# A change to a kernel

A Trainium2 kernel in Tile for eight cores. Each change is traced through the code before it is run; then its result is given, and at the end why.

## The inputs

From the reference program:

~~~python
kernel_name = 'mk_seq_postln_d1_jaxref_r4_1e0df5'
~~~

The reference program's inputs, by name, type and shape, before any split over the cores:

~~~text
L0_attn_x: bfloat16 [16, 1024, 256]
L0_attn_Wi: bfloat16 [256, 256]
L0_attn_bi: bfloat16 [256]
L0_attn_Wg: bfloat16 [256, 256]
L0_attn_bg: bfloat16 [256]
L0_attn_Wo: bfloat16 [256, 256]
L0_attn_bo: bfloat16 [256]
L0_ffn_sim_matrix: bfloat16 [256, 8]
L0_ffn_gates: bfloat16 [8]
L0_ffn_q_proj: bfloat16 [8, 256, 128]
L0_ffn_k_proj: bfloat16 [8, 256, 128]
L0_ffn_v_proj: bfloat16 [8, 256, 128]
L0_ffn_o_proj: bfloat16 [8, 128, 256]
~~~

## The kernel

This version passes the check below.

~~~python
import math
from concourse import mybir, bass
from concourse.libnrt import (
    PhysicalAddress,
    get_dma_mask_from_physical,
    logical_to_physical_core_id,
)
F32 = mybir.dt.float32
BF = mybir.dt.bfloat16
AF = mybir.ActivationFunctionType
ALU = mybir.AluOpType
AX = mybir.AxisListType
NS = 2
NT = 8
C = 256
E = 8
D = 128
GRP = 4
NEG = -1e30
def input_shard_spec():
    return {"L0_attn_x": (("core_a", "core_b", "hbm"), None, None)}
def kernel(tc, ins, outs):
    nc = tc.nc
    out = outs[0]
    x_in = ins["L0_attn_x"]
    with (
        tc.sbuf_pool(name="const", bufs=1) as cp,
        tc.sbuf_pool(name="work", bufs=2) as wp,
        tc.psum_pool(name="ps", bufs=6) as pp,
        tc.psum_pool(name="psm", bufs=2) as pm,
        tc.tile_pool(name="dram", bufs=4, space=bass.MemoryType.DRAM) as dp,
    ):
        _body(tc, nc, ins, x_in, out, cp, wp, pp, pm, dp)
class Streams:
    LAT = 130.0
    HOLD = {"DVE": 300.0, "ACT": 150.0, "POOL": 300.0, "SP": 300.0}
    def __init__(self, slots):
        self.slots = {k: [0.0] * n for k, n in slots.items()}
        self.keys = {}
        self.items = []
        self.free = {}
        self.end = 0.0
        self.cur = None
        self.urgent = None
    def add(self, gen, ready=0.0):
        self.items.append([gen, ready, None])
    def spawn(self, gen):
        self.items.insert(self.items.index(self.cur) + 1, [gen, self.end, None])
    def hold(self, eng):
        if self.urgent not in self.keys:
            return self.HOLD.get(eng, 50.0) * 3
        return self.HOLD.get(eng, 50.0)
    def rel(self, kind, n=1):
        self.slots[kind] += [self.end] * n
    def put(self, key):
        self.keys[key] = self.end
    def spawn_low(self, gen):
        self.items.append([gen, self.end, None])
    def _advance(self, it):
        self.cur = it
        it[2] = next(it[0], None)
        if it[2] is None:
            self.items.remove(it)
    def run(self):
        while self.items:
            best = {}
            for it in list(self.items):
                if it[2] is None:
                    self.end = it[1]
                    self._advance(it)
                while it[2] is not None and it[2][0] == "need" and it[2][1] in self.keys:
                    it[1] = max(it[1], self.keys[it[2][1]])
                    self.end = it[1]
                    self._advance(it)
                if it[2] is None or it[2][0] == "need":
                    continue
                _, eng, dur, acq, lat = it[2]
                t = max(self.free.get(eng, 0.0), it[1])
                if acq is not None:
                    kind, n = acq
                    av = sorted(self.slots[kind])
                    if len(av) < n:
                        continue
                    t = max(t, av[n - 1])
                if eng not in best or eng == "-" and t < best[eng][0] or t < best[eng][0] - self.hold(eng) or t + dur < best[eng][0]:
                    best[eng] = (t, it)
            if not best:
                assert not self.items, "no stream can go on"
                return
            t, it = min(best.values(), key=lambda v: v[0])
            _, eng, dur, acq, lat = it[2]
            if acq is not None:
                kind, n = acq
                self.slots[kind] = sorted(self.slots[kind])[n:]
            if eng != "-":
                self.free[eng] = t + dur
            self.end = it[1] = t + dur + lat
            self._advance(it)
def op(eng, dur, acq=None, lat=Streams.LAT):
    if eng == "-":
        lat = 0.0
    return ("op", eng, dur, acq, lat)
def mm(cols, acq=None, lat=Streams.LAT):
    return op("PE", cols * 0.52, acq, lat)
def need(key):
    return ("need", key)
def _body(tc, nc, ins, x_in, out, cp, wp, pp, pm, dp):
    V, S, G, P = nc.vector, nc.scalar, nc.gpsimd, nc.tensor
    def ps(shape, dt=F32):
        return pp.tile(shape, dt, name="ps")
    ident = cp.tile([128, 128], BF, name="ident")
    G.memset(ident[:], 0.0)
    G.affine_select(out=ident[:], in_=ident[:], compare_op=ALU.not_equal, fill=1.0, base=0,
                    pattern=[[-1, 128]], channel_multiplier=1)
    x_tok = [cp.tile([128, NT, C], BF, name=f"x_tok{s}") for s in range(NS)]
    wnat = {}
    for n in ("Wi", "Wg", "Wo"):
        wnat[n] = cp.tile([128, 2, C], BF, name=f"nat{n}")
    def load_x(s, g):
        nc.sync.dma_start(
            out=x_tok[s][:, g * 4:(g + 1) * 4, :],
            in_=x_in[s, g * 512:(g + 1) * 512, :].rearrange("(i p) c -> p i c", p=128),
        )
    load_x(0, 0)
    sim = cp.tile([128, 2, E], BF, name="sim")
    nc.scalar.dma_start(out=sim[:], in_=ins["L0_ffn_sim_matrix"].rearrange("(k p) e -> p k e", p=128))
    for n in ("Wg", "Wi", "Wo"):
        nc.scalar.dma_start(out=wnat[n][:], in_=ins[f"L0_attn_{n}"].rearrange("(k p) d -> p k d", p=128))
    brow = cp.tile([6, 128], BF, name="brow")
    for j, n in enumerate(("bi", "bg", "bo")):
        nc.sync.dma_start(out=brow[2 * j:2 * j + 2, :], in_=ins[f"L0_attn_{n}"].rearrange("(k p) -> k p", p=128))
    load_x(0, 1)
    bo_pad = cp.tile([128, C], BF, name="bo_pad")
    G.memset(bo_pad[:], 0.0)
    nc.sync.dma_start(out=bo_pad[0:1, :], in_=ins["L0_attn_bo"].rearrange("(o c) -> o c", o=1))
    gt = cp.tile([128, E], BF, name="gt")
    nc.sync.dma_start(out=gt[:], in_=ins["L0_ffn_gates"].rearrange("(o e) -> o e", o=1).to_broadcast([128, E]))
    load_x(1, 0)
    wqkv = cp.tile([128, E, 2, 3, D], BF, name="wqkv")
    o_sb = cp.tile([128, E, C], BF, name="o_sb")
    def load_w(j, n):
        for k in range(2):
            nc.sync.dma_start(
                out=wqkv[:, :, k, j, :],
                in_=ins[f"L0_ffn_{n}_proj"][:, k * 128:(k + 1) * 128, :].rearrange("e p d -> p e d"),
            )
    load_w(0, "q")
    load_x(1, 1)
    load_w(1, "k")
    load_w(2, "v")
    nc.sync.dma_start(out=o_sb[:], in_=ins["L0_ffn_o_proj"].rearrange("e p c -> p e c"))
    zer = cp.tile([128, 128], BF, name="zer")
    V.memset(zer[:], 0.0)
    p_z = ps([128, 512])
    for _ in range(7):
        P.matmul(p_z[:], zer[:], zer[:].unsqueeze(1).to_broadcast([128, 4, 128]), start=True, stop=True)
    warm = cp.tile([128, 1], F32, name="warm")
    V.memset(warm[:], 0.0)
    S.activation(warm[:], warm[:], AF.Tanh)
    ones = cp.tile([128, 128], BF, name="ones")
    V.memset(ones[:], 1.0)
    onesf = cp.tile([128, 128], F32, name="onesf")
    V.memset(onesf[:], 1.0)
    mqk = cp.tile([128, 128], BF, name="mqk")
    V.memset(mqk[:], 0.0)
    tri8 = cp.tile([128, E, E], F32, name="tri8")
    V.memset(tri8[:], 1.0)
    nhalf = cp.tile([128, 8], F32, name="nhalf")
    V.memset(nhalf[:], -0.5)
    phalf = cp.tile([128, 8], F32, name="phalf")
    V.memset(phalf[:], 0.5)
    G.affine_select(out=tri8[:], in_=tri8[:], compare_op=ALU.is_gt, fill=0.0, base=0,
                    pattern=[[1, E], [-1, E]], channel_multiplier=0)
    G.affine_select(out=mqk[:], in_=mqk[:], compare_op=ALU.is_ge, fill=NEG, base=0,
                    pattern=[[-1, 128]], channel_multiplier=1)
    wT = {n: cp.tile([128, 2, C], BF, name=f"T{n}") for n in wnat}
    bcol = cp.tile([128, 6], F32, name="bcol")
    bgh = cp.tile([128, 2], F32, name="bgh")
    sgat = cp.tile([128, E], F32, name="sgat")
    simf = cp.tile([128, 2, E], F32, name="simf")
    sq = cp.tile([128, 2, E], F32, name="sq")
    nrm = cp.tile([128, E], F32, name="nrm")
    sn = cp.tile([128, 2, E], F32, name="sn")
    mean = cp.tile([128, E], F32, name="mean")
    sn16 = cp.tile([128, 2, 2, E], BF, name="sn16")
    gmat = cp.tile([128, 2, E], F32, name="gmat")
    g16 = cp.tile([128, 2, 2, E], BF, name="g16")
    bobc = cp.tile([128, 2, 128], BF, name="bobc")
    cst = cp.tile([128, E], F32, name="cst")
    run = Streams({"ps": 6, "A": 3, "yr": 3, "H": 2, "G0": 2, "G1": 2, "T": 8, "pr": 3, "PT": 3, "aoe": 3, "xm": 2, "mbc": 2, "wbc": 3})
    run.urgent = ("xm", 0, 0, 0)
    rel, put, spawn, spawn_low = run.rel, run.put, run.spawn, run.spawn_low
    def weights():
        def one(n):
            yield mm(512, ("ps", 1))
            p_t = ps([128, 2, C], BF)
            for k in range(2):
                for e in range(2):
                    P.transpose(p_t[:, k, e * 128:(e + 1) * 128], wnat[n][:, e, k * 128:(k + 1) * 128], ident[:])
            yield op("DVE", 335)
            V.tensor_copy(wT[n][:], p_t[:])
            rel("ps")
            put(n)
        def bias():
            yield op("PE", 100, ("ps", 1))
            p_b = ps([128, 6], BF)
            P.transpose(p_b[:], brow[:], ident[:6, :6])
            yield op("DVE", 80)
            V.tensor_copy(bcol[:], p_b[:])
            rel("ps")
            yield op("DVE", 80)
            V.tensor_scalar(bgh[:], bcol[:, 2:4], 0.5, None, op0=ALU.mult)
            put("bias")
        run.add(one("Wg"), 3400)
        run.add(prep(), 3600)
        run.add(stage1(0, 0), 3450)
        run.add(bias(), 3800)
        run.add(one("Wi"), 3900)
        run.add(one("Wo"), 5200)
    def prep():
        yield op("DVE", 80)
        V.tensor_copy(simf[:], sim[:])
        yield op("DVE", 90)
        V.tensor_tensor(sq[:], simf[:], simf[:], ALU.mult)
        yield op("PE", 150, ("ps", 1))
        p_n = ps([128, E])
        for k in range(2):
            P.matmul(p_n[:], onesf[:], sq[:, k, :], start=k == 0, stop=k == 1)
        yield op("DVE", 80)
        V.tensor_copy(nrm[:], p_n[:])
        rel("ps")
        yield op("POOL", 1620)
        G.tensor_tensor(nrm[:], nrm[:], phalf[:], ALU.pow)
        yield op("DVE", 80)
        V.tensor_scalar(nrm[:], nrm[:], 1e-12, None, op0=ALU.max)
        yield op("DVE", 120)
        V.reciprocal(nrm[:], nrm[:])
        yield op("DVE", 90)
        V.tensor_tensor(sn[:], simf[:], nrm[:].unsqueeze(1).to_broadcast([128, 2, E]), ALU.mult)
        yield op("PE", 150, ("ps", 1))
        p_m = ps([128, E])
        for k in range(2):
            P.matmul(p_m[:], onesf[:], sn[:, k, :], start=k == 0, stop=k == 1)
        yield op("DVE", 80)
        V.tensor_scalar(mean[:], p_m[:], 1.0 / C, None, op0=ALU.mult)
        rel("ps")
        yield op("DVE", 90)
        V.tensor_tensor(sn[:], sn[:], mean[:].unsqueeze(1).to_broadcast([128, 2, E]), ALU.subtract)
        yield op("DVE", 90)
        V.tensor_copy(sn16[:, :, 0, :], sn[:])
        yield op("DVE", 90)
        V.tensor_tensor(sn16[:, :, 1, :], sn[:], sn16[:, :, 0, :], ALU.subtract)
        yield need("bias")
        yield op("DVE", 330)
        for k in range(2):
            V.tensor_scalar(bobc[:, k, :], ones[:], bcol[:, 4 + k:5 + k], None, op0=ALU.mult)
        yield op("PE", 400, ("ps", 1))
        p_g = ps([128, 3, 2, E])
        for hh in range(2):
            for k in range(2):
                P.matmul(p_g[:, hh], wnat["Wo"][:, k, hh * 128:(hh + 1) * 128], sn16[:, k, :, :], start=k == 0, stop=k == 1)
        for k in range(2):
            P.matmul(p_g[:, 2], bobc[:, k, :], sn16[:, k, :, :], start=k == 0, stop=k == 1)
        yield op("DVE", 160)
        V.tensor_copy(gmat[:], p_g[:, 0:2, 0, :])
        V.tensor_copy(cst[:], p_g[:, 2, 0, :])
        yield op("DVE", 170)
        V.tensor_tensor(gmat[:], gmat[:], p_g[:, 0:2, 1, :], ALU.add)
        V.tensor_tensor(cst[:], cst[:], p_g[:, 2, 1, :], ALU.add)
        rel("ps")
        yield op("DVE", 80)
        V.tensor_copy(g16[:, :, 0, :], gmat[:])
        yield op("DVE", 90)
        V.tensor_tensor(g16[:, :, 1, :], gmat[:], g16[:, :, 0, :], ALU.subtract)
        put("prep")
        yield op("ACT", 100)
        S.activation(sgat[:], gt[:], AF.Tanh, scale=0.5)
        yield op("DVE", 80)
        V.tensor_scalar(sgat[:], sgat[:], 0.5, 0.5, op0=ALU.mult, op1=ALU.add)
        put("sgat")
    x1 = [cp.tile([128, NT, C], BF, name=f"x1_{s}") for s in range(NS)]
    qT = [cp.tile([128, 1024], BF, name=f"qT{s}") for s in range(NS)]
    kT = [cp.tile([128, 1024], BF, name=f"kT{s}") for s in range(NS)]
    vv = [cp.tile([128, NT, D], BF, name=f"vv{s}") for s in range(NS)]
    VMIN = 1e-24 * 1e-5 / C
    scale = 1.0 / math.sqrt(D)
    carry = [cp.tile([128, 2], F32, name=f"carry{s}") for s in range(NS)]
    m_bc = {}
    w_bc = {}
    xm_t = {}
    def stage1(s, g):
        yield op("-", 0, ("A", 1))
        yield op("-", 0, ("H", 1))
        yield mm(1024, ("ps", 1))
        p_t = ps([128, 2, 512], BF)
        xT = wp.tile([128, 2, 512], BF, name="xT")
        for k in range(2):
            for i in range(4):
                P.transpose(p_t[:, k, i * 128:(i + 1) * 128], x_tok[s][:, g * 4 + i, k * 128:(k + 1) * 128], ident[:])
        yield op("ACT", 480)
        S.copy(xT[:, 0, :], p_t[:, 0, :])
        yield op("ACT", 480)
        S.copy(xT[:, 1, :], p_t[:, 1, :])
        rel("ps")
        first = (s, g) == (0, 0)
        hF = wp.tile([128, 2, 512], F32, name="hF")
        hB = wp.tile([128, 2, 512], BF, name="hB")
        hL = wp.tile([128, 2, 512], BF, name="hL")
        pu = {}
        def inp(e):
            yield need("Wi")
            yield mm(1024, ("ps", 1))
            p_u = ps([128, 512])
            for k in range(2):
                P.matmul(p_u[:], wT["Wi"][:, k, e * 128:(e + 1) * 128], xT[:, k, :], start=k == 0, stop=k == 1)
            pu[e] = p_u
            put(("u", s, g, e))
        def gate(e):
            yield op("-", 0, (f"G{e}", 1))
            om = wp.tile([128, 512], F32, name=f"om{e}")
            th = wp.tile([128, 512], F32, name=f"th{e}")
            yield need("Wg")
            yield need("bias")
            yield mm(1024, ("ps", 1))
            p_g = ps([128, 512])
            for k in range(2):
                P.matmul(p_g[:], wT["Wg"][:, k, e * 128:(e + 1) * 128], xT[:, k, :], start=k == 0, stop=k == 1)
            yield op("ACT", 570)
            S.activation(th[:], p_g[:], AF.Tanh, bias=bgh[:, e:e + 1], scale=0.5)
            rel("ps")
            yield need(("u", s, g, e))
            p_u = pu[e]
            yield op("POOL", 577)
            G.tensor_scalar(om[:], th[:], -0.5, 0.5, op0=ALU.mult, op1=ALU.add)
            if first:
                yield op("DVE", 663)
                V.scalar_tensor_tensor(om[:], p_u[:], bcol[:, e:e + 1], om[:], op0=ALU.add, op1=ALU.mult)
            else:
                ub = wp.tile([128, 512], F32, name="ub", bufs=1)
                yield op("ACT", 560)
                S.activation(ub[:], p_u[:], AF.Identity, bias=bcol[:, e:e + 1])
                yield op("POOL", 1110)
                G.tensor_tensor(om[:], ub[:], om[:], ALU.mult)
            rel("ps")
            yield op("DVE" if first else "POOL", 335 if first else 577, lat=0)
            (V if first else G).tensor_scalar(th[:], th[:], 0.5, 0.5, op0=ALU.mult, op1=ALU.add)
            if g == 1:
                yield need(("h", s, 0, e))
            yield op("DVE", 1120)
            init = 0.0 if g == 0 else carry[s][:, e:e + 1]
            V.tensor_tensor_scan(hF[:, e, :], th[:], om[:], init, ALU.mult, ALU.add)
            rel(f"G{e}")
            put(("hs", s, g, e))
            if g == 0:
                yield op("POOL", 95)
                G.tensor_copy(carry[s][:, e:e + 1], hF[:, e, 511:512])
            put(("h", s, g, e))
            yield op("ACT", 520)
            S.copy(hB[:, e, :], hF[:, e, :])
            put(("hB", s, g, e))
            if e == 0 or not first:
                yield op("POOL", 1105)
                G.tensor_tensor(hL[:, e, :], hF[:, e, :], hB[:, e, :], ALU.subtract)
            else:
                yield op("DVE", 620)
                V.tensor_tensor(hL[:, e, :], hF[:, e, :], hB[:, e, :], ALU.subtract)
            put(("hL", s, g, e))
        spawn(inp(1))
        spawn(inp(0))
        spawn(gate(1))
        spawn(gate(0))
        yield need(("hs", s, g, 0))
        yield mm(2048, ("ps", 2))
        ys = []
        for j in range(2):
            p_y = ps([128, 2, C])
            ys.append(p_y)
            P.matmul(p_y[:], ones[:], bo_pad[:].unsqueeze(1).to_broadcast([128, 2, C]), start=True, stop=False)
            P.matmul(p_y[:], ident[:], x_tok[s][:, g * 4 + 2 * j:g * 4 + 2 * j + 2, :], start=False, stop=False)
            if j == 0:
                yield op("PE", 0)
        mv = wp.tile([128, 4, 2], F32, name="mv1", bufs=3)
        st = wp.tile([128, 4, 6], F32, name="st1", bufs=3)
        for k in range(2):
            yield need(("hB", s, g, k))
            if k == 0:
                yield need("Wo")
            yield mm(1024)
            for i in range(4):
                P.matmul(ys[i // 2][:, i % 2, :], hB[:, k, i * 128:(i + 1) * 128], wT["Wo"][:, k, :],
                         start=False, stop=k == 1 and i % 2 == 1)
        def logits():
            yield need("prep")
            yield need(("hL", s, g, 0))
            yield need(("hL", s, g, 1))
            yield op("PE", 900, ("ps", 1))
            p_l = ps([128, 4, 2, E])
            for i in range(4):
                tt = slice(i * 128, (i + 1) * 128)
                for k in range(2):
                    P.matmul(p_l[:, i, :, :], xT[:, k, tt], sn16[:, k, :, :], start=k == 0, stop=False)
                for k in range(2):
                    P.matmul(p_l[:, i, :, :], hB[:, k, tt], g16[:, k, :, :], start=False, stop=False)
                for k in range(2):
                    P.matmul(p_l[:, i, 0, :], hL[:, k, tt], g16[:, k, 0, :], start=False, stop=k == 1)
            L = wp.tile([128, 4, E], F32, name="L", bufs=3)
            yield op("DVE", 100)
            V.tensor_tensor(L[:], p_l[:, :, 1, :], cst[:].unsqueeze(1).to_broadcast([128, 4, E]), ALU.add)
            yield op("DVE", 100)
            V.tensor_tensor(L[:], p_l[:, :, 0, :], L[:], ALU.add)
            rel("ps")
            rel("H")
            Ls[s, g] = L
            put(("L", s, g))
        spawn(logits())
        for i in range(4):
            yield op("DVE", 331, lat=130 if i == 3 else 0)
            V.bn_stats(st[:, i, :], ys[i // 2][:, i % 2, :])
        yield op("DVE", 300)
        for i in range(4):
            V.bn_aggr(mv[:, i, :], st[:, i, :])
        sv = wp.tile([128, 4], F32, name="sv", bufs=3)
        yield op("POOL", 1130)
        G.tensor_scalar(sv[:], mv[:, :, 1], VMIN, None, op0=ALU.max)
        G.tensor_tensor(sv[:], sv[:], nhalf[:, :4], ALU.pow)
        def norm():
            rstd = wp.tile([128, 4], F32, name="rstd", bufs=3)
            nmr = wp.tile([128, 4], F32, name="nmr", bufs=3)
            yield op("POOL", 1320)
            G.tensor_scalar(rstd[:], mv[:, :, 1], 1e-5, None, op0=ALU.add)
            G.tensor_scalar(nmr[:], mv[:, :, 0], -1.0, None, op0=ALU.mult)
            G.tensor_tensor(rstd[:], rstd[:], nhalf[:, :4], ALU.pow)
            G.tensor_tensor(nmr[:], nmr[:], rstd[:], ALU.mult)
            for i in range(4):
                yield op("ACT", 451)
                S.activation(x1[s][:, g * 4 + i, :], ys[i // 2][:, i % 2, :], AF.Identity,
                             bias=nmr[:, i:i + 1], scale=rstd[:, i:i + 1])
                if i % 2:
                    rel("ps")
            put(("x1", s, g))
        spawn(norm())
        yield need(("L", s, g))
        yield need("sgat")
        L = Ls[s, g]
        yield op("DVE", 110)
        V.scalar_tensor_tensor(L[:], L[:], 1.0 / math.sqrt(C), sv[:].unsqueeze(2).to_broadcast([128, 4, E]),
                               op0=ALU.mult, op1=ALU.mult)
        yield op("DVE", 110)
        V.tensor_tensor(L[:], L[:], sgat[:].unsqueeze(1).to_broadcast([128, 4, E]), ALU.subtract)
        df = wp.tile([128, 4, E, E], F32, name="df", bufs=1)
        eq = wp.tile([128, 4, E, E], F32, name="eq", bufs=1)
        rank = wp.tile([128, 4, E], F32, name="rank")
        m0 = wp.tile([128, 4, E], F32, name="m0")
        cnt = wp.tile([128, 4], F32, name="cnt")
        two = wp.tile([128, 4], F32, name="two")
        mask = wp.tile([128, E, 4], BF, name="mask", bufs=3)
        mask_ie = mask[:].rearrange("p e i -> p i e")
        yield op("DVE", 420)
        V.tensor_tensor(df[:], L[:].unsqueeze(2).to_broadcast([128, 4, E, E]),
                        L[:].unsqueeze(3).to_broadcast([128, 4, E, E]), ALU.subtract)
        V.tensor_scalar(m0[:], L[:], 0.0, None, op0=ALU.is_gt)
        yield op("DVE", 1500)
        V.scalar_tensor_tensor(eq[:], df[:], 0.0, tri8[:].unsqueeze(1).to_broadcast([128, 4, E, E]),
                               op0=ALU.is_equal, op1=ALU.mult)
        V.tensor_reduce(cnt[:], m0[:], AX.X, ALU.add)
        V.scalar_tensor_tensor(eq[:], df[:], 0.0, eq[:], op0=ALU.is_gt, op1=ALU.add)
        V.tensor_scalar(two[:], cnt[:], 0.0, 2.0, op0=ALU.is_equal, op1=ALU.mult)
        V.tensor_reduce(rank[:], eq[:], AX.X, ALU.add)
        V.tensor_tensor(cnt[:], cnt[:], two[:], ALU.add)
        yield op("DVE", 110)
        V.tensor_tensor(mask_ie, rank[:], cnt[:].unsqueeze(2).to_broadcast([128, 4, E]), ALU.is_lt)
        masks[s, g] = mask
        put(("mask", s, g))
        if (s, g) != (0, 0):
            m_bc[s, g] = yield from spread(mask, "m", 2, ("mbc", 1))
            put(("bc", s, g))
        def weigh():
            rl = wp.tile([128, 4, E], F32, name="rl")
            mx = wp.tile([128, 4], F32, name="mx")
            ex = wp.tile([128, 4, E], F32, name="ex")
            sm = wp.tile([128, 4], F32, name="sm")
            wgt = wp.tile([128, E, 4], BF, name="wgt")
            yield op("DVE", 100)
            V.tensor_scalar(rl[:], L[:], 0.0, None, op0=ALU.max)
            yield op("DVE", 100)
            V.tensor_reduce(mx[:], rl[:], AX.X, ALU.max)
            yield op("DVE", 100)
            V.tensor_tensor(rl[:], rl[:], mx[:].unsqueeze(2).to_broadcast([128, 4, E]), ALU.subtract)
            yield op("ACT", 120)
            S.activation(ex[:], rl[:], AF.Exp)
            yield op("DVE", 100)
            V.tensor_tensor(ex[:], ex[:], mask_ie, ALU.mult)
            yield op("DVE", 100)
            V.tensor_reduce(sm[:], ex[:], AX.X, ALU.add)
            yield op("DVE", 100)
            V.reciprocal(sm[:], sm[:])
            yield op("DVE", 100)
            V.tensor_tensor(wgt[:].rearrange("p e i -> p i e"), ex[:],
                            sm[:].unsqueeze(2).to_broadcast([128, 4, E]), ALU.mult)
            w_bc[s, g] = yield from spread(wgt, "w", 3, ("wbc", 1))
            put(("w", s, g))
            rel("A")
        spawn(weigh())
    def spread(t, name, bufs, acq):
        yield op("PE", 150, ("ps", 1))
        p_m = ps([32, 128], BF)
        P.transpose(p_m[:], t[:].rearrange("p e i -> p (e i)"), ident[:])
        rows = wp.tile([32, 128], BF, name=f"rows_{name}")
        yield op("DVE", 131)
        V.tensor_copy(rows[:], p_m[:])
        rel("ps")
        scr = dp.tile([32, 128], BF, name=f"scr_{name}")
        yield op("SP", 600, lat=2600)
        nc.sync.dma_start(out=scr[:], in_=rows[:])
        yield op("SP", 600, acq, lat=1000)
        bc = wp.tile([128, E, 512], BF, name=f"bc_{name}", bufs=bufs)
        for h in range(2):
            if h:
                yield op("SP", 600, lat=3000)
            nc.sync.dma_start(out=bc[:, h * 4:(h + 1) * 4, :].rearrange("p e t -> p (e t)"),
                              in_=scr[h * 16:(h + 1) * 16, :].rearrange("(o r) t -> o (r t)", o=1).to_broadcast([128, E * 256]))
        return bc
    def masked(s, g):
        yield need(("x1", s, g))
        yield op("-", 0, ("xm", 1))
        yield mm(1024, ("ps", 1))
        p_t = ps([128, 2, 512], BF)
        x1T = wp.tile([128, 2, 512], BF, name="x1T", bufs=1)
        for k in range(2):
            for i in range(4):
                P.transpose(p_t[:, k, i * 128:(i + 1) * 128], x1[s][:, g * 4 + i, k * 128:(k + 1) * 128], ident[:])
        yield op("ACT", 480)
        S.copy(x1T[:, 0, :], p_t[:, 0, :])
        yield op("ACT", 480)
        S.copy(x1T[:, 1, :], p_t[:, 1, :])
        rel("ps")
        xm = wp.tile([128, E, 2, 512], BF, name="xm")
        xm_t[s, g] = xm
        if (s, g) == (0, 0):
            yield need(("mask", s, g))
            yield op("-", 0, ("mbc", 1))
            bc = wp.tile([128, E, 512], BF, name="bc_m")
            mask = masks[s, g]
            def one(e):
                yield mm(512, ("ps", 1))
                p_b = ps([128, 512])
                for i in range(4):
                    P.matmul(p_b[:, i * 128:(i + 1) * 128], mask[:, e, i:i + 1].to_broadcast([128, 128]), ident[:],
                             start=True, stop=True)
                yield op("ACT", 480)
                S.copy(bc[:, e, :], p_b[:])
                rel("ps")
                yield op("DVE", 602)
                V.tensor_tensor(xm[:, e, :, :], x1T[:], bc[:, e, :].unsqueeze(1).to_broadcast([128, 2, 512]), ALU.mult)
                put(("xm", s, g, e))
                if e == E - 1:
                    rel("mbc")
            for e in reversed(range(E)):
                spawn(one(e))
        else:
            yield need(("bc", s, g))
            def part(es, eng, dur, t):
                for e in es:
                    yield op(eng, dur, lat=0)
                    t.tensor_tensor(xm[:, e, :, :], x1T[:], m_bc[s, g][:, e, :].unsqueeze(1).to_broadcast([128, 2, 512]), ALU.mult)
                    put(("xm", s, g, e))
                put(("xmd", s, g, eng))
            spawn(part((0, 1, 2, 4, 5, 6), "DVE", 602, V))
            spawn(part((3, 7), "POOL", 2200, G))
            yield need(("xmd", s, g, "POOL"))
            yield need(("xmd", s, g, "DVE"))
            yield op("-", 0)
            rel("mbc")
    def moe():
        for s in range(NS):
            for g in range(2):
                yield need(("xm", s, g, 0))
                xm = xm_t[s, g]
                for j, dst in ((0, qT), (1, kT)):
                    p_q = pm.tile([128, 512], F32, name="psm")
                    for e in range(E):
                        yield need(("xm", s, g, e))
                        for k in range(2):
                            yield mm(512, lat=0)
                            P.matmul(p_q[:], wqkv[:, e, k, j, :], xm[:, e, k, :], start=e + k == 0, stop=e + k == E)
                    run.end += Streams.LAT
                    spawn(evac(dst[s][:, g * 512:(g + 1) * 512], p_q[:], ("qk", s, g, j), scale if j == 0 else 1.0))
                p_v = pm.tile([128, 4, D], F32, name="psm")
                for i in range(4):
                    for e in range(E):
                        if e % 2 == 0:
                            yield mm(512, lat=0)
                        for k in range(2):
                            P.matmul(p_v[:, i, :], xm[:, e, k, i * 128:(i + 1) * 128], wqkv[:, e, k, 2, :],
                                     start=e + k == 0, stop=e + k == E)
                rel("xm")
                run.end += Streams.LAT
                spawn(evac(vv[s][:, g * 4:(g + 1) * 4, :], p_v[:], ("moe", s, g)))
    def evac(dst, src, key=None, mul=1.0):
        yield op("ACT", 480)
        S.activation(dst, src, AF.Copy, scale=mul)
        if key is not None:
            put(key)
    def attn_tile(c, s, qi, i_c):
        yield need(("qk", s, qi // 4, 0))
        yield need(("qk", s, qi // 4, 1))
        yield op("-", 0, ("T", 1))
        if i_c == 0:
            ots[c] = wp.tile([128, chunks[c][2], C], BF, name=f"ot{chunks[c][2]}", bufs=2 if chunks[c][2] > 1 else 4)
        ot_dst = ots[c][:, i_c, :]
        nk = qi + 1
        nb = (nk + 3) // 4
        i = qi % 4
        yield op("-", 0, ("pr", 1))
        pr = wp.tile([128, 1024], BF, name="pr", bufs=3)
        yield mm(nk * 128 + 128, ("ps", nb))
        rm = wp.tile([128, 2], F32, name="rm", bufs=8)
        pss = []
        for b in range(nb):
            n = min(4, nk - 4 * b) * 128
            p_s = ps([128, 512])
            last = b == nb - 1
            P.matmul(p_s[:, :n], qT[s][:, qi * 128:(qi + 1) * 128], kT[s][:, b * 512:b * 512 + n], start=True, stop=not last)
            if last:
                P.matmul(p_s[:, n - 128:n], ident[:], mqk[:], start=False, stop=True)
            pss.append((p_s, n))
        for b, (p_s, n) in enumerate(pss):
            yield op("DVE", 65 + 1.04 * n)
            V.tensor_reduce(rm[:, b:b + 1], p_s[:, :n], AX.X, ALU.max, negate=True)
        if nb == 2:
            yield op("DVE", 70)
            V.tensor_tensor(rm[:, 0:1], rm[:, 0:1], rm[:, 1:2], ALU.min)
        rs = wp.tile([128, 2], F32, name="rs", bufs=8)
        for b, (p_s, n) in enumerate(pss):
            yield op("ACT", 200 + 0.83 * n)
            S.activation(pr[:, b * 512:b * 512 + n], p_s[:, :n], AF.Exp, bias=rm[:, 0:1],
                         accum_out=rs[:, b:b + 1])
            rel("ps")
        dg = wp.tile([128, 128], BF, name="dg", bufs=8)
        if nb == 2:
            yield op("DVE", 70)
            V.tensor_tensor(rs[:, 0:1], rs[:, 0:1], rs[:, 1:2], ALU.add)
        yield op("DVE", 75)
        V.reciprocal(rs[:, 0:1], rs[:, 0:1])
        yield op("POOL", 210)
        G.tensor_scalar(dg[:], ident[:], rs[:, 0:1], None, op0=ALU.mult)
        yield op("-", 0, ("PT", 1))
        PT = wp.tile([128, NT, 128], BF, name="PT", bufs=3)
        pts = []
        for b in range(nb):
            n = min(4, nk - 4 * b)
            yield mm(n * 128, ("ps", 1))
            p_t = ps([128, 4, 128])
            for j in range(n):
                kb = 4 * b + j
                P.matmul(p_t[:, j, :], pr[:, kb * 128:(kb + 1) * 128], dg[:], start=True, stop=True)
            pts.append((p_t, n))
            if b == 1 and s == 1:
                yield op("DVE", 65 + 133 * n)
                V.tensor_copy(PT[:, 4 * b:4 * b + n, :], p_t[:, :n, :])
            else:
                yield op("ACT", 50 + 106 * n, lat=130 if b == nb - 1 else 0)
                S.copy(PT[:, 4 * b:4 * b + n, :], p_t[:, :n, :])
            rel("ps")
        rel("pr")
        yield need(("moe", s, qi // 4))
        yield mm(nk * 128, ("ps", 1))
        p_o = ps([128, 128])
        for kb in range(nk):
            P.matmul(p_o[:], vv[s][:, kb, :], PT[:, kb, :], start=kb == 0, stop=kb == nk - 1)
        rel("PT")
        ao = wp.tile([128, 128], BF, name="ao", bufs=8)
        yield op("ACT", 160)
        S.copy(ao[:], p_o[:])
        rel("ps")
        yield need(("w", s, qi // 4))
        wb = w_bc[s, qi // 4]
        late = s == 1 and qi < 4
        if late:
            if not arena:
                yield op("-", 0, ("mbc", 1))
                arena.append(wp.tile([128, E, 512], BF, name="bc_m"))
            aoe = arena[0][:, :, qi * 128:(qi + 1) * 128]
        else:
            yield op("-", 0, ("aoe", 1))
            aoe = wp.tile([128, E, 128], BF, name="aoe", bufs=3)
        yield op("DVE", 600)
        V.tensor_tensor(aoe[:] if not late else aoe, ao[:].unsqueeze(1).to_broadcast([128, E, 128]),
                        wb[:, :, i * 128:(i + 1) * 128], ALU.mult)
        (spawn_low if late else spawn)(attn_out(c, s, qi, ot_dst, aoe, late))
    def attn_out(c, s, qi, ot_dst, aoe, late):
        pe_res = s == 1
        yield mm(4 * 256, ("ps", 1), 0)
        y = ps([128, C])
        for e in range(E):
            if e == 4:
                yield mm(5 * 256 if pe_res else 4 * 256)
            P.matmul(y[:], aoe[:, e, :], o_sb[:, e, :], start=e == 0, stop=pe_res is False and e == E - 1)
        if pe_res:
            P.matmul(y[:], ident[:], x1[s][:, qi, :], start=False, stop=True)
        if not late:
            rel("aoe")
        if pe_res:
            yr = y
        else:
            yield op("DVE", 331, ("yr", 1))
            yr = wp.tile([128, C], F32, name="yr", bufs=3)
            V.tensor_tensor(yr[:], y[:], x1[s][:, qi, :], ALU.add)
            rel("ps")
        st = wp.tile([128, 6], F32, name="st2", bufs=8)
        yield op("DVE", 331)
        V.bn_stats(st[:], yr[:])
        mv = wp.tile([128, 2], F32, name="mv2", bufs=8)
        yield op("DVE", 75)
        V.bn_aggr(mv[:], st[:])
        rstd = wp.tile([128, 1], F32, name="rstd2", bufs=8)
        nmr = wp.tile([128, 1], F32, name="nmr2", bufs=8)
        yield op("POOL", 900)
        G.tensor_scalar(rstd[:], mv[:, 1:2], 1e-5, None, op0=ALU.add)
        G.tensor_tensor(rstd[:], rstd[:], nhalf[:, :1], ALU.pow)
        G.tensor_scalar(nmr[:], mv[:, 0:1], rstd[:], -1.0, op0=ALU.mult, op1=ALU.mult)
        yield op("ACT", 451)
        S.activation(ot_dst, yr[:], AF.Identity, bias=nmr[:], scale=rstd[:])
        rel("ps" if pe_res else "yr")
        rel("T")
        wleft[s, qi // 4] -= 1
        if wleft[s, qi // 4] == 0:
            rel("wbc")
        left[c] -= 1
        if left[c] == 0:
            yield op("POOL", 700)
            finish_chunk(c)
    arena = []
    ots = {}
    wleft = {(s, g): 4 for s in range(NS) for g in range(2)}
    Ls = {}
    masks = {}
    pid = nc.sync.partition_id()
    chunks = [(0, 0, 4), (0, 4, 4), (1, 0, 2), (1, 2, 2), (1, 4, 1), (1, 5, 1), (1, 6, 1), (1, 7, 1)]
    recv = [nc.dram_tensor(f"recv{c}", [128, 7, n, C], BF) for c, (_, _, n) in enumerate(chunks)]
    with tc.collective(replica_groups=[list(range(8))], shared_outs=[r[:] for r in recv], sems=len(chunks)) as cc:
        def collect(c, i):
            s, t0, n = chunks[c]
            nc.sync.dma_start(
                out=out[:, (t0 + i) * 128:(t0 + i + 1) * 128, :].rearrange("(r s) p c -> p s r c", s=2)[:, s, 1:, :],
                in_=recv[c][:, :, i, :], cond=pid == 0)
        def send(c, ot):
            for arm in tc.SwitchCoreId([mybir.EngineType.Pool], n=256):
                par = arm.node_id_4 & 1
                rank = arm.logical % 8
                zero = logical_to_physical_core_id(arm.logical - rank, par, trn_type="TRN2")
                if rank == 0:
                    if c == 0:
                        cc.wait_entry_barrier(synchronizes=[])
                else:
                    pa = PhysicalAddress.from_phys(zero)
                    cc.remote_dma(recv[c][:, rank - 1, :, :], ot[:], remote_sem=cc.sems[c],
                                  pid=pa.pnc, routing_id=pa.rid,
                                  dma_engine_mask=get_dma_mask_from_physical(arm.pa.phys, zero))
        def receive(c):
            yield op("POOL", 400)
            for arm in tc.SwitchCoreId([mybir.EngineType.Pool], n=256):
                par = arm.node_id_4 & 1
                rank = arm.logical % 8
                base = arm.logical - rank
                if rank == 0:
                    zero = logical_to_physical_core_id(base, par, trn_type="TRN2")
                    n = 0
                    for r in range(1, 8):
                        src = logical_to_physical_core_id(base + r, par, trn_type="TRN2")
                        n += bin(get_dma_mask_from_physical(src, zero)).count("1")
                    cc.wait_inc(cc.sems[c], n, acquire=[recv[c][:]])
            for i in range(chunks[c][2]):
                yield op("SP", 600)
                collect(c, i)
        def finish_chunk(c):
            s, t0, n = chunks[c]
            nc.scalar.dma_start(
                out=out[s, t0 * 128:(t0 + n) * 128, :].rearrange("(i p) c -> p i c", p=128), in_=ots[c][:])
            send(c, ots[c])
            run.end += 7000.0 if c < 2 else 4000.0
            spawn_low(receive(c))
        left = [n for _, _, n in chunks]
        weights()
        run.add(masked(0, 0))
        run.add(stage1(0, 1), 7500)
        run.add(masked(0, 1))
        run.add(stage1(1, 0), 8500)
        run.add(masked(1, 0))
        run.add(stage1(1, 1), 10500)
        run.add(masked(1, 1))
        for c in (0, 1, 4, 5, 6, 7, 2, 3):
            for i in range(chunks[c][2]):
                run.add(attn_tile(c, chunks[c][0], chunks[c][1] + i, i))
        run.add(moe())
        with tc.manual_schedule():
            run.run()
~~~

## The check

Each version is built for the chip and then run in the instruction-level simulator with its race detector on. The run must end, and the outputs must be finite and agree with the reference within bounds. A version can fail by a data race, a semaphore race, a deadlock, NaN or inf, wrong values, a read of memory that it has not written, or a refusal by the build. The simulator fills memory that was never written with NaN and refuses most reads of bytes that still belong to an earlier tile. Tile gives a tile its slot at its first write; tiles of one tag take their slots in the order in which the code first writes them, while other ready work may be reordered; a deadlock over slots is found when the kernel is built. The race detector takes semaphore waits and drains, with what follows from them, as order. Queue order serves between TensorE's matmuls and transposes, except in the row-tile case below; on another engine it does not order a compute instruction's write after an earlier compute instruction's read, whatever the distance. It also counts as data races, when nothing orders them, two engines on one PSUM bank and 32-partition quadrant, reads included; two matmuls from different row tiles of one tiling mode into one bank and quadrant; and two Pool instructions in which different Q7 cores both read or both write the same 16 partitions, the cores being counted from each operand's start partition. A wait on an engine's compute instruction covers its earlier compute instructions. Most reads of SBUF or PSUM bytes last written under another tensor's name are refused, padding included.

## Change 1, to the kernel above

~~~diff
--- before.py
+++ after.py
@@ -187,7 +187,7 @@
     g16 = cp.tile([128, 2, 2, E], BF, name="g16")
     bobc = cp.tile([128, 2, 128], BF, name="bobc")
     cst = cp.tile([128, E], F32, name="cst")
-    run = Streams({"ps": 6, "A": 3, "yr": 3, "H": 2, "G0": 2, "G1": 2, "T": 8, "pr": 3, "PT": 3, "aoe": 3, "xm": 2, "mbc": 2, "wbc": 3})
+    run = Streams({"ps": 6, "A": 3, "x1T": 2, "yr": 3, "H": 2, "G0": 2, "G1": 2, "T": 8, "pr": 3, "PT": 3, "aoe": 3, "xm": 2, "mbc": 2, "wbc": 3})
     run.urgent = ("xm", 0, 0, 0)
     rel, put, spawn, spawn_low = run.rel, run.put, run.spawn, run.spawn_low
     def weights():
@@ -211,9 +211,10 @@
             yield op("DVE", 80)
             V.tensor_scalar(bgh[:], bcol[:, 2:4], 0.5, None, op0=ALU.mult)
             put("bias")
-        run.add(one("Wg"), 3400)
-        run.add(prep(), 3600)
-        run.add(stage1(0, 0), 3450)
+        run.add(one("Wg"), 3700)
+        run.add(masked(0, 0))
+        run.add(stage1(0, 0), 3750)
+        run.add(prep(), 2900)
         run.add(bias(), 3800)
         run.add(one("Wi"), 3900)
         run.add(one("Wo"), 5200)
@@ -237,6 +238,7 @@
         V.reciprocal(nrm[:], nrm[:])
         yield op("DVE", 90)
         V.tensor_tensor(sn[:], simf[:], nrm[:].unsqueeze(1).to_broadcast([128, 2, E]), ALU.mult)
+        yield need(("u", 0, 0, 1))
         yield op("PE", 150, ("ps", 1))
         p_m = ps([128, E])
         for k in range(2):
@@ -358,12 +360,8 @@
             yield op("ACT", 520)
             S.copy(hB[:, e, :], hF[:, e, :])
             put(("hB", s, g, e))
-            if e == 0 or not first:
-                yield op("POOL", 1105)
-                G.tensor_tensor(hL[:, e, :], hF[:, e, :], hB[:, e, :], ALU.subtract)
-            else:
-                yield op("DVE", 620)
-                V.tensor_tensor(hL[:, e, :], hF[:, e, :], hB[:, e, :], ALU.subtract)
+            yield op("POOL", 1105)
+            G.tensor_tensor(hL[:, e, :], hF[:, e, :], hB[:, e, :], ALU.subtract)
             put(("hL", s, g, e))
         spawn(inp(1))
         spawn(inp(0))
@@ -419,18 +417,18 @@
         yield op("DVE", 300)
         for i in range(4):
             V.bn_aggr(mv[:, i, :], st[:, i, :])
-        sv = wp.tile([128, 4], F32, name="sv", bufs=3)
-        yield op("POOL", 1130)
-        G.tensor_scalar(sv[:], mv[:, :, 1], VMIN, None, op0=ALU.max)
-        G.tensor_tensor(sv[:], sv[:], nhalf[:, :4], ALU.pow)
+        sr = wp.tile([128, 2, 4], F32, name="sr", bufs=3)
+        nmr = wp.tile([128, 4], F32, name="nmr", bufs=3)
+        sv, rstd = sr[:, 0, :], sr[:, 1, :]
+        yield op("DVE", 71, lat=0)
+        V.tensor_scalar(sv, mv[:, :, 1], VMIN, None, op0=ALU.max)
+        yield op("DVE", 71)
+        V.tensor_scalar(rstd, mv[:, :, 1], 1e-5, None, op0=ALU.add)
+        yield op("POOL", 1620)
+        G.tensor_tensor(sr[:].rearrange("p a i -> p (a i)"), sr[:].rearrange("p a i -> p (a i)"), nhalf[:], ALU.pow)
         def norm():
-            rstd = wp.tile([128, 4], F32, name="rstd", bufs=3)
-            nmr = wp.tile([128, 4], F32, name="nmr", bufs=3)
-            yield op("POOL", 1320)
-            G.tensor_scalar(rstd[:], mv[:, :, 1], 1e-5, None, op0=ALU.add)
-            G.tensor_scalar(nmr[:], mv[:, :, 0], -1.0, None, op0=ALU.mult)
-            G.tensor_tensor(rstd[:], rstd[:], nhalf[:, :4], ALU.pow)
-            G.tensor_tensor(nmr[:], nmr[:], rstd[:], ALU.mult)
+            yield op("DVE", 71)
+            V.scalar_tensor_tensor(nmr[:], mv[:, :, 0], -1.0, rstd, op0=ALU.mult, op1=ALU.mult)
             for i in range(4):
                 yield op("ACT", 451)
                 S.activation(x1[s][:, g * 4 + i, :], ys[i // 2][:, i % 2, :], AF.Identity,
@@ -443,7 +441,7 @@
         yield need("sgat")
         L = Ls[s, g]
         yield op("DVE", 110)
-        V.scalar_tensor_tensor(L[:], L[:], 1.0 / math.sqrt(C), sv[:].unsqueeze(2).to_broadcast([128, 4, E]),
+        V.scalar_tensor_tensor(L[:], L[:], 1.0 / math.sqrt(C), sv.unsqueeze(2).to_broadcast([128, 4, E]),
                                op0=ALU.mult, op1=ALU.mult)
         yield op("DVE", 110)
         V.tensor_tensor(L[:], L[:], sgat[:].unsqueeze(1).to_broadcast([128, 4, E]), ALU.subtract)
@@ -471,6 +469,33 @@
         V.tensor_tensor(mask_ie, rank[:], cnt[:].unsqueeze(2).to_broadcast([128, 4, E]), ALU.is_lt)
         masks[s, g] = mask
         put(("mask", s, g))
+        if first:
+            bc = wp.tile([128, E, 512], BF, name="bc_m")
+            run.slots["mbc"] = run.slots["mbc"][1:]
+            def one(e):
+                yield mm(512, ("ps", 1))
+                p_b = ps([128, 512])
+                for i in range(4):
+                    P.matmul(p_b[:, i * 128:(i + 1) * 128], mask[:, e, i:i + 1].to_broadcast([128, 128]), ident[:],
+                             start=True, stop=True)
+                if e in (1, 4):
+                    yield op("DVE", 598)
+                    V.tensor_copy(bc[:, e, :], p_b[:])
+                else:
+                    yield op("ACT", 480)
+                    S.copy(bc[:, e, :], p_b[:])
+                rel("ps")
+                yield need(("x1T", s, g))
+                yield op("DVE", 602)
+                xm = xm_t[s, g]
+                V.tensor_tensor(xm[:, e, :, :], x1Ts[0][:], bc[:, e, :].unsqueeze(1).to_broadcast([128, 2, 512]), ALU.mult)
+                put(("xm", s, g, e))
+                ndone.append(e)
+                if len(ndone) == E:
+                    rel("mbc")
+                    rel("x1T")
+            for e in reversed(range(E)):
+                spawn(one(e))
         if (s, g) != (0, 0):
             m_bc[s, g] = yield from spread(mask, "m", 2, ("mbc", 1))
             put(("bc", s, g))
@@ -523,9 +548,10 @@
     def masked(s, g):
         yield need(("x1", s, g))
         yield op("-", 0, ("xm", 1))
+        yield op("-", 0, ("x1T", 1))
         yield mm(1024, ("ps", 1))
         p_t = ps([128, 2, 512], BF)
-        x1T = wp.tile([128, 2, 512], BF, name="x1T", bufs=1)
+        x1T = wp.tile([128, 2, 512], BF, name="x1T")
         for k in range(2):
             for i in range(4):
                 P.transpose(p_t[:, k, i * 128:(i + 1) * 128], x1[s][:, g * 4 + i, k * 128:(k + 1) * 128], ident[:])
@@ -536,27 +562,9 @@
         rel("ps")
         xm = wp.tile([128, E, 2, 512], BF, name="xm")
         xm_t[s, g] = xm
+        put(("x1T", s, g))
         if (s, g) == (0, 0):
-            yield need(("mask", s, g))
-            yield op("-", 0, ("mbc", 1))
-            bc = wp.tile([128, E, 512], BF, name="bc_m")
-            mask = masks[s, g]
-            def one(e):
-                yield mm(512, ("ps", 1))
-                p_b = ps([128, 512])
-                for i in range(4):
-                    P.matmul(p_b[:, i * 128:(i + 1) * 128], mask[:, e, i:i + 1].to_broadcast([128, 128]), ident[:],
-                             start=True, stop=True)
-                yield op("ACT", 480)
-                S.copy(bc[:, e, :], p_b[:])
-                rel("ps")
-                yield op("DVE", 602)
-                V.tensor_tensor(xm[:, e, :, :], x1T[:], bc[:, e, :].unsqueeze(1).to_broadcast([128, 2, 512]), ALU.mult)
-                put(("xm", s, g, e))
-                if e == E - 1:
-                    rel("mbc")
-            for e in reversed(range(E)):
-                spawn(one(e))
+            x1Ts.append(x1T)
         else:
             yield need(("bc", s, g))
             def part(es, eng, dur, t):
@@ -571,6 +579,7 @@
             yield need(("xmd", s, g, "DVE"))
             yield op("-", 0)
             rel("mbc")
+            rel("x1T")
     def moe():
         for s in range(NS):
             for g in range(2):
@@ -604,6 +613,8 @@
     def attn_tile(c, s, qi, i_c):
         yield need(("qk", s, qi // 4, 0))
         yield need(("qk", s, qi // 4, 1))
+        if s == 0:
+            yield ("op", "-", 0, None, 1500.0)
         yield op("-", 0, ("T", 1))
         if i_c == 0:
             ots[c] = wp.tile([128, chunks[c][2], C], BF, name=f"ot{chunks[c][2]}", bufs=2 if chunks[c][2] > 1 else 4)
@@ -731,6 +742,8 @@
             yield op("POOL", 700)
             finish_chunk(c)
     arena = []
+    x1Ts = []
+    ndone = []
     ots = {}
     wleft = {(s, g): 4 for s in range(NS) for g in range(2)}
     Ls = {}
@@ -782,7 +795,6 @@
             spawn_low(receive(c))
         left = [n for _, _, n in chunks]
         weights()
-        run.add(masked(0, 0))
         run.add(stage1(0, 1), 7500)
         run.add(masked(0, 1))
         run.add(stage1(1, 0), 8500)
~~~

### Trace

1. The diff in order, altered objects only.
 - `Streams` gains a slot kind `"x1T": 2`.
 - `weights()` now adds `masked(0, 0)` and moves `prep()` after `stage1(0, 0)`, with new ready times.
 - `prep` gains `need(("u", 0, 0, 1))` before `p_m`.
 - `hL` is always written by Pool.
 - `sv`, `rstd` become halves of one tile `sr` [128, 2, 4]. `nmr` moves out of `norm()`, and one Pool pow covers 8 columns.
 - The (0,0) mask broadcast moves from `masked` into `stage1`, with copies of e = 1 and 4 on DVE; lists `x1Ts` and `ndone` are added.
 - `x1T` goes from one buffer to two.
 - `attn_tile` for s = 0 gains a 1500 ns model delay.

2. Space. `x1T` is 2·512·2 = 2048 B, so it grows by 2048 B. `sv` and `rstd` (16 B each, padded to 32, three buffers each, 192 B) become `sr` (32 B by 3, 96 B). Net growth is 1952 B, and the total is near the limit, so it is added up.
 - Const pool. `ident` 256, `x_tok` 8192, `wnat` 3072, `sim` 32, `brow` 256, `bo_pad` 512, `gt` 32, `wqkv` 12288, `o_sb` 4096: 28736. `zer`, `warm`, `ones`, `onesf`, `mqk`, `tri8`, `nhalf`, `phalf`: 1632. `wT` 3072. The small ones from `bcol` to `cst`: 1088. `x1` 8192, `qT`, `kT`, `vv` 4096 each, `carry` 64: 20544. Sum 55072.
 - Work pool. `xT` 4096, `hF` 8192, `hB` 4096, `hL` 4096, `om*`/`th*` 16384, `ub` 2048: 38912. `mv1` 96, `st1` 288, `L` 384, `sr` 96, `nmr` 96: 960. `df`, `eq` 2048. `rank`, `m0`, `cnt`, `two`, `mask` 832. `weigh` tiles 768, rows 1024. `bc_m` 16384, `bc_w` 24576, `x1T` 4096, `xm` 32768. `ot*` 8192, `pr` 6144, `rm`, `rs` 512, `dg` 2048, `PT` 6144, `ao` 2048, `aoe` 6144, `yr` 3072, the four `*2` tiles 1024. Sum 157696.
 - Total 212768 B. The Trainium skill, on its SBUF page, gives about 208 KiB usable, that is 224 − 16 KiB = 212992 B. It fits with very little left. Whether the builder also reserves small constants is not printed, so a margin this thin remains the main doubt.

3. Can the new `need(("u", 0, 0, 1))` close a cycle? `put(("u", ...))` comes from `inp(1)`, which needs only `Wi`, `xT` and one `ps`. `Wi` comes from `one("Wi")`, which needs no prep. `prep` waits while holding no `ps`, since `rel("ps")` follows the copy into `nrm`. `gate` needs `bias` and `Wg`, neither of which waits on prep. `logits` needs prep after that. No cycle arises.

4. PSUM slots. For (0,0), two `p_u` and two `p_g` take 4 of 6, and gates give both back before `ys` takes 2. `("H", 1)` bounds how many stage1 streams run ahead to 2: (1,0) waits for `rel("H")` in a logits stream. `one(e)` takes a bank, copies it, and does `rel("ps")` before `need(("x1T", s, g))`, so no bank is held while waiting for x1T. This is better placed than a hold across the wait would be; `norm` can still release `ys`.

5. `sr`. DVE writes `sv` (columns 0–3) and `rstd` (4–7) before Pool's `G.tensor_tensor(sr..., sr..., nhalf[:], ALU.pow)` reads all 8. `nhalf` is [128, 8], so shapes match and every element is initialised. VMIN is about 3.9e-32, whose −0.5 power is finite. `norm()` then computes mean·(−1)·rstd, the same value as before, with both tensor inputs starting at partition 0. Both readers are emitted after the pow. All operands are SBUF, legal for Pool.

6. Does a fourth `sr` or `nmr` find three live ones? `("A", 1)` has three slots, given back at the end of `weigh`, after `L` has read `sv`. `norm` is spawned before that and needs only DVE and ACT, and the mask, broadcast and weighing follow far later on a path that runs several microseconds. The removed `rstd` had `bufs=3` under the same streams, and the new chain issues its reader earlier in `norm`.

7. The moved broadcast. `one(e)` is spawned in reverse, so it runs 0..7. `bc[:, e, :]` is written by ACT or DVE, and each multiply reads the same `e`; all eight slices are thus written before read. `xm_t[s, g]` and `x1Ts[0]` are read after `need(("x1T", 0, 0))`. In `masked`, `put(("x1T", s, g))` precedes `x1Ts.append(x1T)`, which raises the question of an empty list. No `yield` stands between them, so the append runs in the same `next()`. `x1Ts` and `ndone` are bound before `run.run()`.

8. `mbc` count. `run.slots["mbc"][1:]` takes one of two at the first mask. Only `spread` for (0,1) or later could have taken slots before; its stage1 starts at 7500 and its scan waits on `("h", 0, 0, e)`, so (0,0) is ahead. `rel("mbc")` comes once, when `len(ndone) == E`, after all eight multiplies are emitted. This is sound for any completion order, where `e == E - 1` alone would not have been.

9. `x1T` slots. `masked(0,0)` and (0,1) hold two. (1,0) needs an `xm` first, released in `moe` after (0,0), whose eight multiplies must already be out (`need(("xm", s, g, e))`). Later ones release after both `xmd` keys, hence after their last `x1T` read. No stream holds `x1T` while waiting for something that another `x1T` holder alone provides.

10. Attention delay. `("op", "-", 0, None, 1500.0)` has five fields. All tiles of a chunk start from the same key times, so after it they are equal, and strict comparisons keep list order: `i_c == 0` creates `ots[c]` before `i_c == 1` indexes it. Chunk 0 precedes chunk 1, since both shift alike, so the entry barrier stays with c = 0 first.

11. Engine changes. `hL` on Pool reads SBUF `hF`, `hB` only. DVE reads `p_b` after the matmuls into that bank, an order Tile derives from tile accesses; other banks are separate tiles. The Trainium skill on PSUM lets VectorE read it and write bf16 to SBUF. Pool operands all start at partition 0, so each Q7 core keeps its own partitions.

12. Weighing. No race, cycle or wrong value was found. The riskiest new access is `x1Ts[0][:]` in `one(e)`, closed by `yield need(("x1T", s, g))` and the append in the same step. The remaining doubt is the thin SBUF margin. The forecast is a pass.

Verdict before the run: it passes the check (chance of passing: 77 in 100).

### Result

The version passed the check.

## Why change 1 passed

A near version deadlocked:

~~~text
concourse.bass_interp.DeadlockException: Deadlock detected!
Tile x1T_938 (needed by I-958, InstTensorCopy from kernel.py::556) is waiting for a slot of tag 'x1T' (without tag= or offset=, a tile's tag is its name) of pool 'work' (bufs=1); all of that tag's slots are held by x1T_770.
If the tiles on a line above must be live at the same time, raise bufs= for their tag or give some of them another tag.
Core 0, ins I-962, InstTensorCopy from kernel.py::558 deadlocked waiting for instruction I-958, InstTensorCopy from kernel.py::556 to start in instruction I-962
[cut]
~~~

From that version to this one:

~~~diff
--- before.py
+++ after.py
@@ -188,5 +188,5 @@
     bobc = cp.tile([128, 2, 128], BF, name="bobc")
     cst = cp.tile([128, E], F32, name="cst")
-    run = Streams({"ps": 6, "A": 3, "yr": 3, "H": 2, "G0": 2, "G1": 2, "T": 8, "pr": 3, "PT": 3, "aoe": 3, "xm": 2, "mbc": 2, "wbc": 3})
+    run = Streams({"ps": 6, "A": 3, "x1T": 2, "yr": 3, "H": 2, "G0": 2, "G1": 2, "T": 8, "pr": 3, "PT": 3, "aoe": 3, "xm": 2, "mbc": 2, "wbc": 3})
     run.urgent = ("xm", 0, 0, 0)
     rel, put, spawn, spawn_low = run.rel, run.put, run.spawn, run.spawn_low
@@ -491,6 +491,8 @@
                 V.tensor_tensor(xm[:, e, :, :], x1Ts[0][:], bc[:, e, :].unsqueeze(1).to_broadcast([128, 2, 512]), ALU.mult)
                 put(("xm", s, g, e))
-                if e == E - 1:
+                ndone.append(e)
+                if len(ndone) == E:
                     rel("mbc")
+                    rel("x1T")
             for e in reversed(range(E)):
                 spawn(one(e))
@@ -547,7 +549,8 @@
         yield need(("x1", s, g))
         yield op("-", 0, ("xm", 1))
+        yield op("-", 0, ("x1T", 1))
         yield mm(1024, ("ps", 1))
         p_t = ps([128, 2, 512], BF)
-        x1T = wp.tile([128, 2, 512], BF, name="x1T", bufs=1)
+        x1T = wp.tile([128, 2, 512], BF, name="x1T")
         for k in range(2):
             for i in range(4):
@@ -577,4 +580,5 @@
             yield op("-", 0)
             rel("mbc")
+            rel("x1T")
     def moe():
         for s in range(NS):
@@ -740,4 +744,5 @@
     arena = []
     x1Ts = []
+    ndone = []
     ots = {}
     wleft = {(s, g): 4 for s in range(NS) for g in range(2)}
~~~

The weak place is `x1T`. The change moves its (0, 0) readers out of `masked(0, 0)` into the `one(e)` streams that `stage1` spawns after the mask. `masked(0, 1)` waits for `("x1", 0, 1)` but not for those multiplies, so its copies can be emitted first.

The near version kept `bufs=1`. Its message says that x1T_938, needed by I-958, waits for a slot held by x1T_770, and that I-962 waits for I-958 to start. The two TensorCopies match the pair of `S.copy(x1T[...])` lines. Likely, multiplies reading x1T_770, or ACT copies into `bc` that feed them, stood behind I-958 in the fixed schedule, so the slot could not be freed; the message does not name them. The rule, a new tile of a full tag waits for a holder's release, comes from the message.

`x1T = wp.tile([128, 2, 512], BF, name="x1T")` takes the pool's two buffers, so tile (0, 1) needs no release. `("x1T", 1)` with the count at `len(ndone) == E` holds the third tile back. `("xm", 1)` does so too, since `moe` emits `rel("xm")` only after needing all eight products; two buffers without the new gate were not run. In the earlier passing kernel, with `bufs=1`, no explicit gate is printed: likely its modelled order alone protected it.

On a chip. No chip run of this version is shown, and a pass in the simulator leaves that open.

The trace in hindsight. Step 9 decided it: two tiles, and the third held back through `xm`. It never says that the (0, 1) copies can precede the (0, 0) multiplies, and step 12 calls `x1Ts[0][:]` the riskiest access, whereas the near run broke on the `x1T` slot.

Step 7 is false in "so it runs 0..7": that is only list order, and emission may differ, since e = 1 and 4 copy on DVE. Step 8's release count relies on no order among the eight. Step 4 goes too far in "gates give both back before `ys` takes 2": `need(("hs", s, g, 0))` covers e = 0 only, so the gate of e = 1 may still hold its two banks, which with `ys` makes four of six.

Step 2 recounts to 55072 + 157696 = 212768 B, very close to the usable space of about 208 KiB; the pass settles that it builds. Step 6 on the readers in `norm`, step 8 on (0, 0) being ahead, and step 10 on c = 0 finishing first, rest on modelled times, a guess that the pass bears out only for this schedule.

To carry over. When a hand-ordered schedule moves the readers of a tile into another stream, check that the next tile of that tag that would find the tag full cannot be first written before those readers are emitted, by counting buffers against the gates in front of the write.
